# A change to a kernel

A Trainium2 kernel in Tile. Each change is traced through the code before it is run; then its result is given, and at the end why.

## The inputs

The reference program's inputs, by name, type and shape:

~~~text
x: float32 [6250, 128]
src: int32 [206250]
dst: int32 [206250]
edge_type_9: int32 [206250]
L0_gnn_W: float32 [128, 128]
L0_gnn_b: float32 [128]
L1_gnn_W_msg: float32 [128, 128]
L1_gnn_b_msg: float32 [128]
L1_gnn_edge_embed: float32 [9, 128]
L1_gnn_W_ih: float32 [384, 128]
L1_gnn_W_hh: float32 [384, 128]
L1_gnn_b_ih: float32 [384]
L1_gnn_b_hh: float32 [384]
~~~

## The kernel

This version passes the check below. Parts that the changes do not touch are left out, as marked.

~~~python
import itertools
from contextlib import ExitStack
import concourse.bass as bass
import concourse.tile as tile
from concourse import mybir
from concourse.bass import ds
from concourse.masks import make_identity
from concourse._compat import with_exitstack
F32 = mybir.dt.float32
BF16 = mybir.dt.bfloat16
F32R = mybir.dt.float32r
I32 = mybir.dt.int32
# ... lines 13 to 16 left out
PSUM = bass.MemoryType.PSUM
DRAM = bass.MemoryType.DRAM
P = 128
N = 6250
NB = 49
NP = NB * P
H = 128
TYPES = 9
E = 206250
GT = 16
NG = 101
NT = NG * GT
CB = 7
NCH = NB // CB
EPS = 1e-5
HALF = P // 2
WP = 125
WB = 25
# ... lines 35 to 41 stand in the diff
FRONT = [(0, P)] + [(d, DC) for d in range(P, NP, DC)]
HP = 7
# ... lines 44 to 53 stand in the diff
        bad_i[0:1, 0:1], min_val=0, max_val=1, skip_runtime_bounds_check_because="it is 0 or 1"
    )
    with tc.If(bad), ExitStack() as ctx:
        dram = ctx.enter_context(tc.tile_pool(name="g_dram", bufs=1, space=DRAM))
        one = ctx.enter_context(tc.tile_pool(name="g_one", bufs=1))
        psp = ctx.enter_context(tc.tile_pool(name="g_ps", bufs=1, space=PSUM))
        xg = dram.tile([NP, H], F32, name="xg")
        hg = dram.tile([NP, H], F32, name="hg")
        table = dram.tile([NP, H], F32, name="table_g")
        outg = dram.tile([NP, H], F32, name="outg")
        counts = dram.tile([NP, TYPES], F32, name="counts_g")
        ident = one.tile([P, P], F32, name="g_ident")
        make_identity(nc, ident)
        ones = one.tile([P, P], F32, name="g_ones")
        nc.vector.memset(ones, 1.0)
        eps = one.tile([P, 1], F32, name="g_eps")
        nc.vector.memset(eps, EPS)
        iota = one.tile([P, P], F32, name="g_iota")
        nc.gpsimd.iota(iota, pattern=[[1, P]], base=0, channel_multiplier=0,
                       allow_small_or_imprecise_dtypes=True)
        starts = one.tile([P, NB], F32, name="g_starts")
        nc.gpsimd.iota(starts, pattern=[[P, NB]], base=0, channel_multiplier=0,
                       allow_small_or_imprecise_dtypes=True)
        w0 = one.tile([P, H], F32, name="g_w0")
# ... lines 78 to 84 left out
        for to, of in (
            (w0, w0T),
# ... lines 87 to 89 left out
            (rows_b[:, : 3 * H], b_ih.unsqueeze(0)),
            (rows_b[:, 3 * H : 4 * H], b_hh[2 * H :].unsqueeze(0)),
            (rows_b[:, 4 * H :], b0.unsqueeze(0)),
            (bhh_row, b_hh[: 2 * H].unsqueeze(0)),
            (emb_sb, emb),
            (bmsg_sb, b_msg.partition_broadcast(TYPES)),
        ):
            nc.sync.dma_start(out=to, in_=of)
# ... lines 98 to 102 left out
        nc.sync.dma_start(out=xg[N:, :], in_=zero[: NP - N, :])
        deg = one.tile([P, NB], F32, name="g_deg")
# ... lines 105 to 111 left out
        hot_n = one.tile([P, GT, NB], F32, name="g_hot_n")
        def one_hot(to, values, n):
            nc.vector.tensor_tensor(
                to,
                values.unsqueeze(2).to_broadcast([P, GT, n]),
                iota[:, :n].unsqueeze(1).to_broadcast([P, GT, n]),
                ALU.is_equal,
            )
        with tc.For_i(0, NG) as g:
# ... lines 121 to 123 left out
            one_hot(hot, val, P)
            nc.vector.tensor_scalar(low_i, idx, 7, None, op0=ALU.logical_shift_right)
            nc.vector.tensor_copy(val, low_i)
            one_hot(hot_n, val, NB)
            ps = psp.tile([P, NB], F32, name="g_deg_ps")
            for j in range(GT):
                nc.tensor.matmul(ps, hot[:, j, :], hot_n[:, j, :], start=(j == 0), stop=(j == GT - 1))
            nc.vector.tensor_add(deg, deg, ps)
        norm = one.tile([P, NB], F32, name="g_norm")
        nc.vector.tensor_scalar(norm, deg, 1.0, None, op0=ALU.max)
        nc.scalar.activation(norm, norm, AF.Sqrt)
        nc.vector.reciprocal(norm, norm)
        xb = one.tile([P, H], F32, name="g_xb")
        f = one.tile([P, H], F32, name="g_f")
        st = one.tile([P, 6], F32, name="g_st")
        mv = one.tile([P, 2], F32, name="g_mv")
        rstd = one.tile([P, 1], F32, name="g_rstd")
        def layernorm():
            nc.vector.bn_stats(st, xb)
            nc.vector.bn_aggr(mv, st)
            nc.scalar.activation(rstd, mv[:, 1:2], AF.Sqrt, bias=eps)
            nc.vector.reciprocal(rstd, rstd)
            nc.vector.tensor_scalar(f, xb, mv[:, 0:1], 0.0, op0=ALU.subtract, op1=ALU.max)
# ... lines 147 to 153 left out
        acc = one.tile([P, P], F32, name="g_acc")
        tacc = one.tile([P, TYPES], F32, name="g_tacc")
        hot_t = one.tile([P, GT, TYPES], F32, name="g_hot_t")
        def sums_to(w, of, types):
# ... lines 158 to 160 left out
            with tc.For_i(0, NG) as g:
# ... lines 162 to 172 left out
                ps = psp.tile([P, P], F32, name="g_acc_ps")
# ... lines 174 to 176 left out
                if types:
                    nc.sync.dma_start(out=typ_i, in_=etype[:, ds(g * GT, GT)])
                    nc.vector.tensor_scalar(val, typ_i, 0.0, float(TYPES - 1), op0=ALU.max, op1=ALU.min)
                    one_hot(hot_t, val, TYPES)
# ... lines 181 to 184 left out
        with tc.For_i(0, NB) as w:
            sums_to(w, table, True)
            nc.sync.dma_start(out=counts[ds(w * P, P), :], in_=tacc)
            nc.scalar.activation(acc, acc, AF.Relu)
            ps = psp.tile([P, H], F32, name="g_l0_ps")
            nc.tensor.matmul(ps, ones[0:1, :], rows_b[:, 4 * H :], start=True, stop=False)
            nc.tensor.matmul(ps, acc, w0, start=False, stop=True)
            nc.sync.dma_start(out=xb, in_=xg[ds(w * P, P), :])
            nc.vector.tensor_add(xb, xb, ps)
# ... lines 194 to 202 left out
        with tc.For_i(0, NB) as w:
# ... lines 204 to 211 left out
            nc.tensor.matmul(pm, wmsg, acc, start=True, stop=False)
# ... lines 213 to 233 left out
def by_matrix(
# ... lines 235 to 242 left out
    b0: bass.AP,
# ... lines 244 to 251 left out
):
    nc = tc.nc
    full = NB - 1
    tail = N - full * P
    const = ctx.enter_context(tc.tile_pool(name="const", bufs=1))
    early = ctx.enter_context(ExitStack())
    dram = ctx.enter_context(tc.tile_pool(name="dram", bufs=1, space=DRAM))
    flat = dram.tile([NT + 1, 2 * 4 * HALF], I16, name="flat")
    types_d = dram.tile([SPL * TYPES, NP], BF16, name="types_d")
    adj_d = [dram.tile([P, NB, n], BF16, name=f"adj_d{c}") for c, (_, n) in enumerate(BACK)]
    ident = const.tile([P, P], F32, name="ident")
    make_identity(nc, ident)
    ident_b = const.tile([P, P], BF16, name="ident_b")
    nc.vector.tensor_copy(ident_b, ident)
    ones = const.tile([P, P], F32, name="ones")
    nc.vector.memset(ones, 1.0)
    eps = const.tile([P, 1], F32, name="eps")
    nc.vector.memset(eps, EPS)
    iota = const.tile([P, P + 1], BF16, name="iota")
    nc.gpsimd.iota(iota, pattern=[[1, P + 1]], base=0, channel_multiplier=0,
                   allow_small_or_imprecise_dtypes=True)
# ... lines 273 to 281 stand in the diff
    brz = const.tile([P, 2], F32, name="brz")
    emb_s = const.tile([2 * 32 + SPL * TYPES, H], BF16, name="emb_s")
    wsum_sb = const.tile([P, 3 * H], F32, name="wsum_sb")
    reach = const.tile([P, NB], F32, name="reach")
    leave = const.tile([P, NB, len(BACK)], F32, name="leave")
    once = early.enter_context(tc.tile_pool(name="once", bufs=1))
    lo_t = once.tile([P, NW, 2], BF16, name="lo_t")
    code_t = once.tile([P, NW, 2], BF16, name="code_t")
    for t in (lo_t, code_t):
        nc.vector.memset(t[:, WP * WB :, :], 0.0)
    hot = [early.enter_context(tc.tile_pool(name="hot_a", bufs=1))]
    turns = itertools.count()
    def one_hot(to, twice, of):
        n, m = to.shape[1:]
        nc.vector.tensor_tensor(
            to.rearrange("p j (k t) -> p j k t", t=2),
            twice.unsqueeze(2).to_broadcast([P, n, m // 2, 2]),
# ... lines 299 to 314 stand in the diff
            if next(steps, "end") == "end":
                return
    work = early.enter_context(tc.tile_pool(name="work", bufs=2, reuse_waits="tile"))
    adj_odd = early.enter_context(tc.tile_pool(name="adj_odd", bufs=1, reuse_waits="tile"))
    first_place = adj_odd.tile([P, NB, DC], BF16, name="adj").rearrange("p n d -> p (n d)")
    adj_first = first_place[:, : NB * P].rearrange("p (n d) -> p n d", d=P)
    with tc.tile_pool(name="pro", bufs=1) as pro, tc.manual_schedule(engines={mybir.EngineType.DVE}):
        look = ExitStack()
        raw = look.enter_context(tc.tile_pool(name="raw", bufs=1, side="right"))
        pps = look.enter_context(tc.tile_pool(name="turn_ps", bufs=6, space=PSUM))
        dps = look.enter_context(tc.tile_pool(name="row_ps", bufs=1, space=PSUM))
        heads = pro.tile([NG, GT], I32, name="heads")
        dst_i = raw.tile([P, NT], I32, name="dst_i")
        src_i = raw.tile([P, NT], I32, name="src_i")
# ... lines 329 to 333 left out
        nc.vector.memset(xs[:, full, :], 0.0)
        for c in range(NCH):
            lo, hi = c * CB, min((c + 1) * CB, full)
            nc.sync.dma_start(
                out=xs[:, lo:hi, :], in_=x[lo * P : hi * P, :].rearrange("(b p) f -> p b f", p=P)
            )
        nc.sync.dma_start(out=xs[:tail, full, :], in_=x[full * P : N, :])
        starts = raw.tile([NG, P], F32, name="starts")
        nc.gpsimd.iota(starts, pattern=[[2 * WB, P]], base=0, channel_multiplier=0,
                       allow_small_or_imprecise_dtypes=True)
        nodes = pro.tile([P, WB], F32, name="nodes")
        nc.gpsimd.iota(nodes, pattern=[[2, WB]], base=0, channel_multiplier=2 * WB,
# ... lines 346 to 349 left out
        nc.vector.tensor_tensor(
            less,
            heads.unsqueeze(2).to_broadcast([NG, GT, P]),
            starts.unsqueeze(1).to_broadcast([NG, GT, P]),
# ... lines 354 to 359 left out
        nc.vector.tensor_scalar(base, base_ps, 1.0, float(NT - SPAN + 1), op0=ALU.max, op1=ALU.min)
        nc.vector.tensor_scalar(base, base, -1.0, None, op0=ALU.add)
        base_i = pro.tile([P, 2], I32, name="base_i")
        for h in range(2):
            nc.vector.tensor_scalar(base_i[:, h : h + 1], base, float(h * HALF * NT), None, op0=ALU.add)
        span = pro.tile([P, 2, SPAN], I32, name="span")
        for h in range(2):
            nc.gpsimd.indirect_dma_start(
                out=span[:, h, :],
                out_offset=None,
                in_=dst.rearrange("p t -> (p t)").unsqueeze(1),
                in_offset=bass.IndirectOffsetOnAxis(ap=base_i[:, h : h + 1], axis=0),
            )
        nc.vector.tensor_scalar(base, base, 2.0, -1.0, op0=ALU.mult, op1=ALU.add)
        dst_f = raw.tile([P, NT], F32, name="dst_f")
        nc.scalar.copy(dst_f, dst_i)
# ... lines 376 to 378 left out
        nc.scalar.copy(low_b, low_i)
# ... lines 380 to 383 left out
        nc.vector.tensor_scalar(typ_b, typ_i, 0.0, float(TYPES - 1), op0=ALU.max, op1=ALU.min)
# ... lines 385 to 390 left out
        row = pro.tile([P, WB], F32, name="row")
        def search():
            nc.vector.tensor_tensor(
                is_less,
                span.rearrange("p h t -> p (h t)").unsqueeze(1).to_broadcast([P, WB, 2 * SPAN]),
                nodes.unsqueeze(2).to_broadcast([P, WB, 2 * SPAN]),
                ALU.is_lt,
            )
        def search_sums():
            nc.vector.tensor_reduce(row, is_less, AX.X, ALU.add)
            nc.vector.tensor_scalar(row, row, base, 0.0, op0=ALU.add, op1=ALU.max)
            nc.vector.tensor_scalar(row, row, float(4 * HALF), None, op0=ALU.mult)
        st = first_place.bitcast(F32)[:, NB * P - NB * 6 :].rearrange("p (b s) -> p b s", s=6)
        stats_left = iter(range(NB))
        def stats(n):
            for b in itertools.islice(stats_left, n):
                nc.vector.bn_stats(st[:, b, :], xs[:, b, :])
# ... lines 408 to 424 left out
        turned = raw.tile([P, NT // P + 1, 2, 4, HALF], I16, name="turned")
        for k0 in range(0, NT // P + 1, 4):
            k1 = min(k0 + 4, NT // P + 1)
            n = min(P, NT - k0 * P)
            for i, given in enumerate((dst_f, code_b, typ_b, low_b)):
                ps = pps.tile([P, 4, P], F32, name="turn")
                for k in range(k0, k1):
                    n = min(P, NT - k * P)
                    cols = slice(k * P, k * P + n)
                    nc.tensor.matmul(
                        ps[:n, k - k0, :],
                        given[:, cols],
                        ident if given is dst_f else ident_b,
# ... lines 438 to 440 left out
                to = turned[:n, k0:k1, :, i, :]
                halves = ps[:n, : k1 - k0, :].rearrange("p k (h j) -> p k h j", h=2)
                if i in (1, 2):
                    nc.vector.tensor_scalar(to, halves, 1.0, None, op0=ALU.add)
                else:
                    nc.scalar.copy(to, halves)
# ... lines 447 to 449 left out
                search()
            if k0 == 8:
                search_sums()
            if n == P:
                nc.sync.dma_start(
                    out=flat[k0 * P : k1 * P, :].rearrange("(k p) e -> p k e", p=P),
                    in_=turned[:, k0:k1].rearrange("p k h f e -> p k (h f e)"),
                )
            else:
                nc.sync.dma_start(out=flat[k0 * P : NT, :], in_=turned[:n, k0].rearrange("p h f e -> p (h f e)"))
        last_of_search()
        far = raw.tile([1, 4 * P], I16, name="far")
        nc.gpsimd.memset(far, -2.0)
        nc.sync.dma_start(out=flat[NT : NT + 1, :], in_=far)
# ... lines 464 to 472 stand in the diff
        wnd = look.enter_context(tc.tile_pool(name="wnd", bufs=2))
        pps = look.enter_context(tc.tile_pool(name="turn_ps", bufs=5, space=PSUM))
# ... lines 475 to 481 stand in the diff
        mine = [pro.tile([P, WB * ROWS, 2], I16, name=f"mine{d}") for d in range(2)]
        for d in range(2):
            nc.gpsimd.iota(mine[d].rearrange("p (b r) t -> p b r t", r=ROWS),
                           pattern=[[2 * WP, WB], [0, ROWS], [0, 2]], base=d, channel_multiplier=2,
                           allow_small_or_imprecise_dtypes=True)
        rows3 = SPL * TYPES
        both = 32 + rows3
        first_level = TYPES - LEVELS
        levels = pro.tile([P, LEVELS], F32, name="levels")
        nc.gpsimd.iota(levels, pattern=[[-2, LEVELS]], base=-2 * first_level - 1, channel_multiplier=0,
                       allow_small_or_imprecise_dtypes=True)
        nc.gpsimd.tensor_scalar(levels, levels, 0.5, None, op0=ALU.mult)
        sel = pro.tile([P, TYPES, both], BF16, name="sel")
        nc.gpsimd.memset(sel, 0.0)
        top = pro.tile([1, both], BF16, name="top")
        nc.gpsimd.memset(top, 0.0)
        for d in range(2):
            half = slice(d * HALF, (d + 1) * HALF)
            for k in range(TYPES):
                at = 32 * d + k
                last = at + 2 * TYPES + 1
                nc.gpsimd.memset(sel[half, k, at:last:TYPES], 1.0 if k < first_level else 0.5)
                if k > first_level:
                    nc.gpsimd.memset(sel[half, k, at - 1 : last - 1 : TYPES], -0.5)
            nc.gpsimd.memset(top[:, 32 * d + TYPES - 1 : 32 * d + rows3 : TYPES], float(HALF // 2))
        ones_b = pro.tile([TYPES, GB * WP], BF16, name="ones_b")
        nc.gpsimd.memset(ones_b, 1.0)
        counts_p = look.enter_context(tc.tile_pool(name="counts_p", bufs=1, side="right"))
        counts = counts_p.tile([rows3, NW, 2], BF16, name="counts")
        nc.gpsimd.memset(counts[:, WP * WB :, :], 0.0)
        stats(NB)
        mean = once.tile([P, NB], F32, name="mean")
        apart = pro.tile([P, NB], F32, name="apart")
        dev = once.tile([P, NB], F32, name="dev")
        nc.vector.tensor_sub(apart, st[:, :, 1], st[:, :, 4])
        nc.vector.tensor_add(dev, st[:, :, 2], st[:, :, 5])
        nc.vector.tensor_mul(apart, apart, apart)
        nc.vector.scalar_tensor_tensor(dev, apart, float(H // 4), dev, op0=ALU.mult, op1=ALU.add)
        nc.vector.tensor_scalar(dev, dev, 1.0 / H, EPS, op0=ALU.mult, op1=ALU.add)
        nc.vector.tensor_add(mean, st[:, :, 1], st[:, :, 4])
        nc.vector.tensor_add(brz, bih[:, :2], bhh[:, :2])
        sizes = (H, 3 * H, H, H, P + TYPES, 3 * H, SPL * 3 * H // 2)
        ends = list(itertools.accumulate(sizes, initial=NB * P // 2))
# ... lines 525 to 532 stand in the diff
        nc.scalar.dma_start(out=bmsg_f, in_=b_msg.partition_broadcast(TYPES))
        turn_ps = tps.tile([P, 512], F32, name="sums")
        nc.tensor.transpose(turn_ps[:, :P], wmsg_f, ident)
        for i, given in enumerate((emb_f, bmsg_f)):
            nc.tensor.matmul(
                turn_ps[:, P : P + TYPES], given, ident[:TYPES, :TYPES], start=(i == 0), stop=(i == 1)
            )
        nc.scalar.copy(turned_w, turn_ps[:, : P + TYPES])
        both_ps = [tps.tile([P, 512], F32, name="sums") for _ in range(2)]
# ... lines 542 to 548 stand in the diff
        def fetch(b0_, nb):
            got = wnd.tile([P, GB, ROWS, 4, HALF], I16, name="got")
            for b in range(nb):
                nc.gpsimd.indirect_dma_start(
                    out=got[:, b].rearrange("p r f j -> p (r f j)"),
                    out_offset=None,
                    in_=edges_flat,
                    in_offset=bass.IndirectOffsetOnAxis(ap=row_i[:, b0_ + b : b0_ + b + 1], axis=0),
                )
            typ_of[b0_] = wnd.tile([P, GB * WP], BF16, name="typ")
            w0_ = b0_ * WP
# ... lines 560 to 566 stand in the diff
                    inside[:, d, :n].rearrange("p a (j t) -> p a j t", t=2),
                    g[:, :, 0, :].rearrange("p a (j t) -> p a j t", t=2),
                    mine[d][:, b0_ * ROWS : b0_ * ROWS + n].unsqueeze(2).to_broadcast([P, n, HALF // 2, 2]),
                    ALU.is_equal,
                )
            for d in range(2):
                nc.vector.tensor_tensor(
                    fields[:, :n, :, d, :],
                    g[:, :, 1:, :],
                    inside[:, d, :n].unsqueeze(2).to_broadcast([P, n, 3, HALF]),
                    ALU.mult,
                )
            for i in (1, 0, 2):
                for b in range(nb):
                    for r in range(ROWS):
                        nc.tensor.matmul(
                            turns_[i][:, b, :],
                            fields[:, b * ROWS + r, i].rearrange("p d j -> p (d j)"),
                            ident_b,
                            start=(r == 0),
                            stop=(r == ROWS - 1),
                        )
            for i in (1, 0, 2):
                ws = turns_[i][:, :nb, :WP]
                if i == 1:
                    nc.scalar.copy(typ_of[b0_][:, : nb * WP].rearrange("j (b p) -> j b p", p=WP), ws)
                else:
                    to = (code_t, None, lo_t)[i][:, w0_ : w0_ + nb * WP, :]
                    nc.scalar.copy(
                        to.rearrange("j (b p) t -> j b p t", p=WP), ws.unsqueeze(3).to_broadcast([P, nb, WP, 2])
                    )
        def count(b0_, nb):
            n = nb * WP
            typ = typ_of.pop(b0_)[:, :n]
            sums_t = tps.tile([P, 512], F32, name="sums")
            for k in range(TYPES):
                if k < first_level:
                    m = wnd.tile([P, GB * WP], BF16, name="m_dve", bufs=6)
                    nc.vector.tensor_scalar(m[:, :n], typ, float(1 + k), None, op0=ALU.is_equal)
                else:
                    m = wnd.tile([P, GB * WP], BF16, name="m_act", bufs=4)
                    nc.scalar.activation(m[:, :n], typ, AF.Sign, bias=levels[:, k - first_level : k - first_level + 1])
                nc.tensor.matmul(sums_t[:both, :n], sel[:, k, :], m[:, :n], start=(k == 0), stop=False)
            nc.tensor.matmul(sums_t[:both, :n], top, ones_b[:1, :n], start=False, stop=True)
            for d in (0, 1):
                nc.scalar.copy(counts[:, b0_ * WP : b0_ * WP + n, d], sums_t[32 * d : 32 * d + rows3, :n])
        def degrees(c):
            blocks = slice(c * CB, (c + 1) * CB)
            deg = dps.tile([P, CB], F32, name="deg")
            for k in range(CB):
                w = (c * CB + k) * P // 2
# ... lines 618 to 624 left out
            nc.vector.scalar_tensor_tensor(
                scale[:, blocks], deg, 1.0, dev[:, blocks], op0=ALU.max, op1=ALU.mult
            )
            nc.vector.tensor_copy(reach[:, blocks], deg)
            nc.scalar.activation(scale[:, blocks], scale[:, blocks], AF.Sqrt)
        scale = once.tile([P, NB], F32, name="scale")
        shift_ = once.tile([P, NB], F32, name="shift_")
        f_of = {}
        def rows_of(c):
            blocks = slice(c * CB, (c + 1) * CB)
            nc.vector.reciprocal(scale[:, blocks], scale[:, blocks])
            nc.vector.scalar_tensor_tensor(
                shift_[:, blocks], mean[:, blocks], -0.5, scale[:, blocks], op0=ALU.mult, op1=ALU.mult
            )
            if c < NCH - 2:
                f_of[c] = wnd.tile([P, CB, H], F32, name="f1", bufs=1)
            else:
                place = wnd.tile([P, GB * ROWS, 3, 2, HALF], BF16, name="fields")
                place = place.rearrange("p a f d j -> p (a f d j)")[:, : 2 * CB * H]
                f_of[c] = place.bitcast(F32).rearrange("p (b f) -> p b f", f=H)
            for k in range(CB):
                b = c * CB + k
                to, of, by, add = f_of[c][:, k, :], xs[:, b, :], scale[:, b : b + 1], shift_[:, b : b + 1]
                if c >= NCH - 3:
                    nc.scalar.activation(to, of, AF.Identity, bias=add, scale=by)
                else:
                    nc.vector.tensor_scalar(to, of, by, add, op0=ALU.mult, op1=ALU.add)
# ... lines 652 to 665 stand in the diff
            fetch(*groups[i])
            if i >= 1:
                count(*groups[i - 1])
            if i >= 3:
                rows_of(i - 3)
                terms_of(i - 3)
        for s in range(SPL):
            nc.gpsimd.tensor_copy(terms[:, s, :], rest)
            if s + 1 < SPL:
# ... lines 675 to 681 stand in the diff
        degrees(NCH - 2)
# ... lines 683 to 689 stand in the diff
        nc.sync.dma_start(out=types_d, in_=counts.rearrange("p w d -> p (w d)"))
        look.close()
    accp = ctx.enter_context(tc.tile_pool(name="acc_ps", bufs=2, space=PSUM, reuse_waits="tile"))
    def sums(nd, tables, pieces_of):
        acc = accp.tile([P, 512], F32, name="acc")
        twice = nd == P
        def steps():
            for q, tab in enumerate(tables):
                a = pieces_of(q)
                for i in range(HP):
                    for s in range(tab.shape[1]):
                        nc.tensor.matmul(
                            acc[:, : 2 * P].rearrange("f (t n) -> f t n", t=2) if twice else acc[:, :nd],
                            tab[:, s, i, :],
                            a[:, i, :P].unsqueeze(1).to_broadcast([P, 2, P]) if twice else a[:, i, :nd],
                            start=(q == 0 and i == 0 and s == 0),
                            stop=(q == len(tables) - 1 and i == HP - 1 and s == tab.shape[1] - 1),
                        )
                        yield
# ... lines 709 to 831 stand in the diff
        name="tab2b", bufs=1, reuse_waits="tile"
    ) as tab2b, tc.tile_pool(name="f2_p", bufs=2, reuse_waits="tile") as f2p, tc.tile_pool(
        name="back", bufs=4, reuse_waits="tile"
    ) as backp, tc.tile_pool(name="gru", bufs=2, reuse_waits="tile") as gru, tc.tile_pool(name="wide", bufs=3, side="right", reuse_waits="tile") as wide, tc.tile_pool(
        name="gate_ps", bufs=1, space=PSUM
    ) as gps:
        whh_sb = gru_a.tile([P, 3 * H], F32, name="whh_sb", bufs=1)
        tab2 = [
            (tab2a if c < NCH - 2 else tab2b).tile([P, 2, CB, H], F32R, name=f"tab2_{c}") for c in range(NCH)
        ]
        for c in range(NCH):
            f = f2p.tile([P, CB, H], F32, name="f2")
            for k in range(CB):
                b = c * CB + k
                nc.scalar.activation(f[:, k, :], xs[:, b, :], AF.Relu, bias=sh[:, b : b + 1], scale=rstd[:, b : b + 1])
            nc.vector.tensor_copy(tab2[c][:, 0], f)
            nc.vector.tensor_tensor(tab2[c][:, 1], f, tab2[c][:, 0].bitcast(F32), ALU.subtract)
        nc.scalar.dma_start(out=whh_sb, in_=whhT)
        def second_layer(d0, nd, acc):
            nb = nd // P
            b0_ = d0 // P
            types = gru_a.tile([2 * 32 + SPL * TYPES, 512], BF16, name="types")
            for g in range(3):
                nc.sync.dma_start(
                    out=types[32 * g : 32 * g + SPL * TYPES, :nd], in_=types_d[:, d0 : d0 + nd]
                )
            h = gru_a.tile([P, 4, H], F32, name="h", bufs=1)
            for q in sorted({(b0_ + k) // CB for k in range(nb)}):
                lo, hi = max(b0_, q * CB), min(b0_ + nb, (q + 1) * CB)
                part = tab2[q][:, :, lo - q * CB : hi - q * CB, :].bitcast(F32)
                nc.vector.tensor_add(h[:, lo - b0_ : hi - b0_, :], part[:, 0], part[:, 1])
            yield
            hT_ps = gps.tile([P, 512], F32, name="tr", bufs=2)
            for k in range(nb):
                nc.tensor.transpose(hT_ps[:, k * P : (k + 1) * P], h[:, k, :], ident)
            hT = gru_a.tile([P, 512], F32, name="hT")
            nc.vector.tensor_copy(hT[:, :nd], hT_ps[:, :nd])
            yield
            gates = [gps.tile([P, 512], F32, name=f"gate{g}") for g in range(4)]
            for g, ps in ((0, gates[0]), (1, gates[1]), (2, gates[3])):
                nc.tensor.matmul(
                    ps[:, :nd], whh_sb[:, g * H : (g + 1) * H], hT[:, :nd], start=True, stop=(g == 2)
                )
            yield
            sum_sb = gru_a.tile([P, 512], F32, name="sum_sb")
            nc.scalar.copy(sum_sb[:, :nd], acc[:, :nd])
            yield
            for g, ps in enumerate(gates[:3]):
                rows = slice(32 * g, 32 * g + SPL * TYPES)
                nc.tensor.matmul(ps[:, :nd], emb_s[rows, :], types[rows, :nd], start=(g == 2), stop=False)
            for g, ps in enumerate(gates[:3]):
                nc.tensor.matmul(
                    ps[:, :nd], wsum_sb[:, g * H : (g + 1) * H], sum_sb[:, :nd], start=False, stop=True
# ... lines 885 to 887 left out
            nc.scalar.activation(r[:, :nd], gates[0][:, :nd], AF.Sigmoid, bias=brz[:, 0:1])
            nc.scalar.activation(z[:, :nd], gates[1][:, :nd], AF.Sigmoid, bias=brz[:, 1:2])
            n = gru.tile([P, 512], F32, name="ng")
            nc.vector.scalar_tensor_tensor(
                n[:, :nd], gates[3][:, :nd], bhh[:, 2:3], r[:, :nd], op0=ALU.add, op1=ALU.mult
            )
            nc.vector.tensor_add(n[:, :nd], n[:, :nd], gates[2][:, :nd])
            nc.scalar.activation(n[:, :nd], n[:, :nd], AF.Tanh, bias=bih[:, 2:3])
            o = gru.tile([P, 512], F32, name="og")
            nc.vector.tensor_sub(o[:, :nd], hT[:, :nd], n[:, :nd])
            nc.vector.tensor_mul(o[:, :nd], o[:, :nd], z[:, :nd])
            nc.vector.tensor_add(o[:, :nd], o[:, :nd], n[:, :nd])
            yield
            o_ps = gps.tile([P, 512], F32, name="tr", bufs=2)
            for k in range(nb):
                nc.tensor.transpose(o_ps[:, k * P : (k + 1) * P], o[:, k * P : (k + 1) * P], ident)
            res = gru.tile([P, 4, H], F32, name="res")
            nc.vector.tensor_add(
                res[:, :nb, :], xs[:, b0_ : b0_ + nb, :], o_ps[:, :nd].rearrange("p (b f) -> p b f", f=H)
            )
            whole = min(b0_ + nb, full) - b0_
            if whole > 0:
                nc.sync.dma_start(
                    out=out[b0_ * P : (b0_ + whole) * P, :].rearrange("(b p) f -> p b f", p=P),
                    in_=res[:, :whole, :],
                )
            if whole < nb:
                nc.sync.dma_start(out=out[full * P : N, :], in_=res[:tail, whole, :])
        def row_sums(q, c, piece):
            nc.vector.tensor_reduce(leave[:, q * HP : (q + 1) * HP, c], piece, AX.X, ALU.add)
        stages = 6
        before = None
        for c, (d0, nd) in enumerate(BACK):
            pieces = {}
            if 0 <= c - 2 < NB // HP:
                again = backp.tile([P, HP, 512], BF16, name="piece")
# ... lines 924 to 930 left out
                    pieces[q] = wide.tile([P, HP, 512], F32R, name="wide")
# ... lines 932 to 944 left out
            acc, steps = sums(nd, tab2, block)
            after = second_layer(d0, nd, acc)
            ends = spread(NB * 2, stages + 1)
# ... lines 948 to 953 left out
            before = after
# ... lines 955 to 967 left out
def gnn_kernel(tc, *args):
    with tc.tile_pool(name="bad", bufs=1) as pool:
# ... lines 970 to 972 left out
def kernel(**inputs):
# ... lines 974 to 985 left out
    given = {
# ... lines 987 to 1002 left out
    for name, a in given.items():
        arrays[f"in_{name}_dram"] = a
        args.append(nc.dram_tensor(f"in_{name}_dram", a.shape, mybir.dt.from_np(a.dtype), kind="ExternalInput").ap())
    args.append(nc.dram_tensor("out_0_dram", (N, H), F32, kind="ExternalOutput").ap())
# ... lines 1007 to 1010 left out
~~~

## The check

Each version is built for the chip and then run in the instruction-level simulator with its race detector on. The run must end, and the outputs must be finite and agree with the reference within bounds. A version can fail by a data race, a semaphore race, a deadlock, NaN or inf, wrong values, a read of memory that it has not written, or a refusal by the build. The simulator fills memory that was never written with NaN and refuses most reads of bytes that still belong to an earlier tile. Tile gives a tile its slot at its first write; tiles of one tag take their slots in the order in which the code first writes them, while other ready work may be reordered; a deadlock over slots is found when the kernel is built.

## Change 1, to the kernel above

~~~diff
--- before.py
+++ after.py
@@ -35,7 +35,6 @@
 ROWS = 3
 GB = 4
 NW = NP // 2
-TW = 32
 SPAN = 32
 CODES = NB + 1
 DC = 2 * P
@@ -44,10 +43,14 @@
 SPL = 3
 LEVELS = 4
 BY_ACT = (0, 2, 4, 6)
-NARROW = 1
+EV = 30
 BACK = [(0, 3 * P)] + [(d, min(4 * P, NP - d)) for d in range(3 * P, NP, 4 * P)]
 def spread(n, k):
     return [n * (i + 1) // k for i in range(k)]
+def runs():
+    made = [[(c, at, min(EV, n - at)) for at in range(0, n, EV)] for c, (_, n) in enumerate(FRONT)]
+    rest = [ev for evs in made[1:] for ev in evs]
+    return [made[0][:2], made[0][2:]] + [rest[i : i + 2] for i in range(0, len(rest), 2)]
 def general(tc, bad_i, x, src, dst, etype, w0T, b0, wmsgT, b_msg, emb, wihT, whhT, b_ih, b_hh, out):
     nc = tc.nc
     bad = nc.values_load(
@@ -273,9 +276,12 @@
     iota_1 = const.tile([P, P], BF16, name="iota_1")
     nc.vector.tensor_copy(iota_1, iota[:, 1:])
     xs = const.tile([P, NB, H], F32, name="xs")
+    st2 = const.tile([P, NB, 6], F32, name="st2")
     rstd = const.tile([P, NB], F32, name="rstd")
     sh = const.tile([P, NB], F32, name="sh")
-    b0_b = const.tile([P, H], F32, name="b0_b")
+    b0_s = const.tile([SPL, H], BF16, name="b0_s")
+    ones_s = const.tile([SPL, P], BF16, name="ones_s")
+    nc.vector.memset(ones_s, 1.0)
     w0_sb = const.tile([P, H], F32, name="w0_sb")
     bih = const.tile([P, 3], F32, name="bih")
     bhh = const.tile([P, 3], F32, name="bhh")
@@ -299,16 +305,21 @@
             of[:, :m].rearrange("p (k t) -> p k t", t=2).unsqueeze(1).to_broadcast([P, n, m // 2, 2]),
             ALU.is_equal,
         )
-    def hots(w0, place=None):
+    RUNS = runs()
+    windows = list(itertools.accumulate((sum(ev[2] for ev in evs) // 2 for evs in RUNS), initial=0))
+    TW = max(hi - lo for lo, hi in zip(windows[2:], windows[3:]))
+    def hots(k, place=None):
+        w0, w1 = windows[k : k + 2]
+        n = w1 - w0
         if place is None:
             pool = hot[next(turns) % 2]
             hot_l = pool.tile([P, TW, P], BF16, name="hot_l")
             hot_c = pool.tile([P, TW, CODES], BF16, name="hot_c")
         else:
-            hot_l = place[:, : TW * P].rearrange("p (t n) -> p t n", n=P)
-            hot_c = place[:, TW * P : TW * (P + CODES)].rearrange("p (t n) -> p t n", n=CODES)
-        one_hot(hot_l, lo_t[:, w0 : w0 + TW, :], iota)
-        one_hot(hot_c, code_t[:, w0 : w0 + TW, :], iota_1)
+            hot_l = place[:, : n * P].rearrange("p (t n) -> p t n", n=P)
+            hot_c = place[:, n * P : n * (P + CODES)].rearrange("p (t n) -> p t n", n=CODES)
+        one_hot(hot_l[:, :n], lo_t[:, w0:w1, :], iota)
+        one_hot(hot_c[:, :n], code_t[:, w0:w1, :], iota_1)
         return hot_l, hot_c
     def run(steps, n):
         for _ in range(n):
@@ -464,9 +475,7 @@
         look.close()
         tab1_p = early.enter_context(tc.tile_pool(name="tab1_p", bufs=1, side="right"))
         tab1 = [
-            tab1_p.tile([P, SPL, CB, H], BF16, name=f"tab1_{q}")
-            if q < NARROW
-            else tab1_p.tile([P, 2, CB, H], F32R, name=f"tab1_{q}")
+            tab1_p.tile([P, 2, CB, H], F32R, name=f"tab1_{q}")
             for q in range(NCH)
         ]
         look = ExitStack()
@@ -475,7 +484,6 @@
         tps = look.enter_context(tc.tile_pool(name="sums_ps", bufs=2, space=PSUM))
         dps = look.enter_context(tc.tile_pool(name="deg_ps", bufs=1, space=PSUM))
         nc.sync.dma_start(out=w0_sb, in_=w0T)
-        nc.sync.dma_start(out=b0_b, in_=b0.partition_broadcast(P))
         for g in range(3):
             nc.sync.dma_start(out=bih[:, g : g + 1], in_=b_ih[g * H : (g + 1) * H].unsqueeze(1))
             nc.sync.dma_start(out=bhh[:, g : g + 1], in_=b_hh[g * H : (g + 1) * H].unsqueeze(1))
@@ -525,8 +533,8 @@
         wmsg_f, wih_f, emb_f, bmsg_f, turned_w, rest, terms = (
             first_place.bitcast(F32)[:, lo:hi] for lo, hi in zip(ends, ends[1:])
         )
-        emb_f, bmsg_f, rest = emb_f[:TYPES, :], bmsg_f[:TYPES, :], rest[:TYPES, :]
-        terms = terms[:TYPES, :].bitcast(BF16).rearrange("t (s n) -> t s n", s=SPL)
+        emb_f, bmsg_f, rest = emb_f[:TYPES, :], bmsg_f[:TYPES, :], rest[: TYPES + 1, :]
+        terms = terms[: TYPES + 1, :].bitcast(BF16).rearrange("t (s n) -> t s n", s=SPL)
         nc.scalar.dma_start(out=wmsg_f, in_=wmsgT)
         nc.scalar.dma_start(out=wih_f, in_=wihT)
         nc.scalar.dma_start(out=emb_f, in_=emb)
@@ -542,7 +550,9 @@
         nc.tensor.matmul(both_ps[0][:, : 3 * H], turned_w[:, :P], wih_f, start=True, stop=True)
         nc.tensor.matmul(both_ps[1][:TYPES, : 3 * H], turned_w[:, P:], wih_f, start=True, stop=True)
         nc.scalar.copy(wsum_sb, both_ps[0][:, : 3 * H])
-        nc.scalar.copy(rest, both_ps[1][:TYPES, : 3 * H])
+        nc.scalar.copy(rest[:TYPES, :], both_ps[1][:TYPES, : 3 * H])
+        for g in range(3):
+            nc.sync.dma_start(out=rest[TYPES : TYPES + 1, g * H : (g + 1) * H], in_=b0.unsqueeze(0))
         edges_flat = flat.rearrange("t e -> (t e)").unsqueeze(1)
         groups = [(b, min(GB, WB - b)) for b in range(0, WB, GB)]
         typ_of = {}
@@ -560,7 +570,8 @@
             turns_ = {i: pps.tile([P, 4, P], F32, name="turn") for i in (1, 0, 2)}
             n = nb * ROWS
             g = got[:, :nb].rearrange("p b r f j -> p (b r) f j")
-            inside = wnd.tile([P, 2, GB * ROWS, HALF], BF16, name="inside", bufs=1)
+            inside = first_place[:, 2 * NB * (P - 6) - 2 * GB * ROWS * HALF : 2 * NB * (P - 6)]
+            inside = inside.rearrange("p (d a j) -> p d a j", d=2, j=HALF)
             fields = wnd.tile([P, GB * ROWS, 3, 2, HALF], BF16, name="fields")
             for d in range(2):
                 nc.vector.tensor_tensor(
@@ -652,14 +663,9 @@
         def terms_of(c):
             f, tab = f_of.pop(c), tab1[c]
             nc.vector.tensor_scalar(tab[:, 0], f, 0.0, None, op0=ALU.max)
-            if c < NARROW:
-                nc.vector.scalar_tensor_tensor(f, f, 0.0, tab[:, 0], op0=ALU.max, op1=ALU.subtract)
-                nc.vector.tensor_copy(tab[:, 1], f)
-                nc.vector.tensor_tensor(tab[:, 2], f, tab[:, 1], ALU.subtract)
-            else:
-                nc.vector.scalar_tensor_tensor(
-                    tab[:, 1], f, 0.0, tab[:, 0].bitcast(F32), op0=ALU.max, op1=ALU.subtract
-                )
+            nc.vector.scalar_tensor_tensor(
+                tab[:, 1], f, 0.0, tab[:, 0].bitcast(F32), op0=ALU.max, op1=ALU.subtract
+            )
         for i in range(NCH):
             if i >= 3:
                 degrees(i - 3)
@@ -675,7 +681,8 @@
                 nc.gpsimd.tensor_sub(rest, rest, terms[:, s, :])
             for g in range(3):
                 at = 32 * g + s * TYPES
-                nc.sync.dma_start(out=emb_s[at : at + TYPES, :], in_=terms[:, s, g * H : (g + 1) * H])
+                nc.sync.dma_start(out=emb_s[at : at + TYPES, :], in_=terms[:TYPES, s, g * H : (g + 1) * H])
+            nc.sync.dma_start(out=b0_s[s : s + 1, :], in_=terms[TYPES : TYPES + 1, s, :H])
         degrees(NCH - 3)
         count(*groups[NCH - 1])
         rows_of(NCH - 3)
@@ -683,7 +690,7 @@
         early_hots = [hots(0)]
         rows_of(NCH - 2)
         degrees(NCH - 1)
-        early_hots.append(hots(TW, first_place[:, NB * P :]))
+        early_hots.append(hots(1, first_place[:, NB * P :]))
         rows_of(NCH - 1)
         for c in (NCH - 3, NCH - 2, NCH - 1):
             terms_of(c)
@@ -709,123 +716,138 @@
         return acc, steps()
     hot.append(early.enter_context(tc.tile_pool(name="hot_b", bufs=1)))
     with tc.tile_pool(name="adj_even", bufs=1, reuse_waits="tile") as adj_even, tc.tile_pool(
-        name="wide1", bufs=3, reuse_waits="tile"
+        name="wide1", bufs=4, reuse_waits="tile"
     ) as wide1p, tc.tile_pool(
-        name="ev_ps", bufs=3, space=PSUM, reuse_waits="tile"
+        name="ev_ps", bufs=2, space=PSUM, reuse_waits="tile"
     ) as evp, tc.manual_schedule(
         engines={mybir.EngineType.PE, mybir.EngineType.Activation, mybir.EngineType.DVE}
     ):
-        def build(adj, batch, parts):
-            hot_l, hot_c = batch
+        def build(k):
+            hot_l, hot_c = ready.pop(k)
+            t = 0
             made = []
-            for part in parts:
-                ps = evp.tile([P, 2, 512], F32, name="ev")
-                for j in range(8):
-                    t = part * 8 + j
-                    for d in range(2):
-                        half = slice(d * HALF, (d + 1) * HALF)
-                        nc.tensor.matmul(
-                            ps[:, d, j * NB : (j + 1) * NB],
-                            hot_l[half, t, :],
-                            hot_c[half, t, :NB],
-                            start=True,
-                            stop=True,
-                        )
-                made.append((part, ps))
-            for part, ps in made:
+            for c, at, n in RUNS[k]:
+                banks = 3 if n % 3 == 0 else 2
+                ps = evp.tile([P, 3, 512], F32, name="ev")
+                for d in range(n):
+                    half = slice(d % 2 * HALF, (d % 2 + 1) * HALF)
+                    slot = d // banks
+                    nc.tensor.matmul(
+                        ps[:, d % banks, slot * NB : (slot + 1) * NB],
+                        hot_l[half, t + d // 2, :],
+                        hot_c[half, t + d // 2, :NB],
+                        start=True,
+                        stop=True,
+                    )
+                t += n // 2
+                made.append((c, at, n, banks, ps))
+            for c, at, n, banks, ps in made:
+                if c not in adjs:
+                    adjs[c] = (adj_even if c % 2 else adj_odd).tile([P, NB, DC], BF16, name="adj")
                 nc.scalar.copy(
-                    adj[:, :, part * 16 : (part + 1) * 16].rearrange("p n (j d) -> p n j d", d=2),
-                    ps[:, :, : 8 * NB].rearrange("p d (j n) -> p n j d", n=NB),
-                )
+                    adjs[c][:, :, at : at + n].rearrange("p n (j d) -> p n j d", d=banks),
+                    ps[:, :banks, : n // banks * NB].rearrange("p d (j n) -> p n j d", n=NB),
+                )
+        def blocks_of(c):
+            d0, nd = FRONT[c]
+            return slice(d0 // P, (d0 + nd) // P)
         def first_layer(c, acc):
             d0, nd = FRONT[c]
             nb = nd // P
-            blocks = slice(d0 // P, d0 // P + nb)
             r = work.tile([P, DC], F32, name="rl", bufs=1)
             nc.scalar.activation(r[:, :nd], acc[:, :nd], AF.Relu)
             yield
             ps = acc[:, DC : 2 * DC].rearrange("p (b f) -> p b f", f=H)
+            nc.tensor.matmul(
+                ps[:, :nb], ones_s, b0_s.unsqueeze(1).to_broadcast([SPL, nb, H]), start=True, stop=False
+            )
             for k in range(nb):
-                nc.tensor.matmul(ps[:, k, :], r[:, k * P : (k + 1) * P], w0_sb, start=True, stop=True)
+                nc.tensor.matmul(
+                    ps[:, k, :], r[:, k * P : (k + 1) * P], w0_sb, start=False, stop=(k == nb - 1)
+                )
             yield
-            x2 = xs[:, blocks, :]
-            y = work.tile([P, DC // P, H], F32, name="y", bufs=1)
-            nc.vector.tensor_tensor(y[:, :nb], ps[:, :nb], b0_b.unsqueeze(1).to_broadcast([P, nb, H]), ALU.add)
-            nc.vector.tensor_add(x2, x2, y[:, :nb])
+            x2 = xs[:, blocks_of(c), :]
+            nc.vector.tensor_add(x2, x2, ps[:, :nb])
+            for k in range(nb):
+                nc.vector.bn_stats(st2[:, d0 // P + k, :], x2[:, k, :])
+        def norm(blocks=None):
+            if blocks is None:
+                return
+            part = st2[:, blocks, :]
+            m, v = sh[:, blocks], rstd[:, blocks]
+            nc.vector.tensor_sub(m, part[:, :, 1], part[:, :, 4])
+            nc.vector.tensor_add(v, part[:, :, 2], part[:, :, 5])
+            nc.vector.tensor_mul(m, m, m)
+            nc.vector.scalar_tensor_tensor(v, m, float(H // 4), v, op0=ALU.mult, op1=ALU.add)
+            nc.vector.tensor_add(m, part[:, :, 1], part[:, :, 4])
             yield
-            st = work.tile([P, DC // P, 6], F32, name="st2")
-            mv = work.tile([P, DC // P, 2], F32, name="mv2", bufs=3)
-            for k in range(nb):
-                nc.vector.bn_stats(st[:, k, :], x2[:, k, :])
-                nc.vector.bn_aggr(mv[:, k, :], st[:, k, :])
+            nc.scalar.activation(v, v, AF.Sqrt, bias=eps, scale=1.0 / H)
             yield
-            nc.scalar.activation(rstd[:, blocks], mv[:, :nb, 1], AF.Sqrt, bias=eps)
-            nc.vector.reciprocal(rstd[:, blocks], rstd[:, blocks])
-            nc.vector.scalar_tensor_tensor(
-                sh[:, blocks], mv[:, :nb, 0], -1.0, rstd[:, blocks], op0=ALU.mult, op1=ALU.mult
-            )
-        RUN = 32
-        cast_at = {0: (1, 2), 2: (3,), 3: (4,), 4: (5,), 5: (6,)}
-        TOTAL = (NARROW * SPL + (NCH - NARROW) * 2) * HP
-        ROUNDS = DC // RUN
-        batches = [d // 2 for d in range(0, NP, 2 * TW)]
-        ready = early_hots
-        made = len(ready)
-        adjs = {}
-        before, late = None, iter(())
+            nc.vector.reciprocal(v, v)
+            nc.vector.scalar_tensor_tensor(m, m, -0.5, v, op0=ALU.mult, op1=ALU.mult)
         NC = len(FRONT)
-        for c in range(NC + 1):
-            d0, nd = FRONT[c] if c < NC else (NP, 0)
-            acc, steps = None, iter(())
-            wide = {}
-            if c > 0:
-                done = adjs.pop(c - 1)
-                n = FRONT[c - 1][1]
-                acc, steps = sums(
-                    n, tab1, lambda q, done=done, wide=wide: wide[q] if q >= NARROW else done[:, q * HP : (q + 1) * HP]
-                )
-            if c < NC:
-                adjs[c] = (adj_even if c % 2 else adj_odd).tile([P, NB, DC], BF16, name="adj") if c > 0 else adj_first
-            rounds = nd // RUN if c < NC else ROUNDS
-            ends = spread(TOTAL, rounds)
-            def cast(q):
-                wide[q] = wide1p.tile([P, HP, DC], F32R, name="wide1")
-                make = nc.scalar.copy if (q - NARROW) % 2 == 0 else nc.vector.tensor_copy
-                make(wide[q][:, :, :n], done[:, q * HP : (q + 1) * HP, :n])
-            for r in range(rounds):
-                casts = cast_at.get(r, ()) if c > 0 else ()
-                for q in casts:
-                    if r == 0:
-                        cast(q)
-                if c < NC:
-                    at = d0 + r * RUN
-                    per = 2 * TW // RUN
-                    if at % (2 * TW) == 0 and made < len(batches) and len(ready) < 2:
-                        ready.append(hots(batches[made]))
-                        made += 1
-                    o = r // per * 2 * TW
-                    first = r % per * (RUN // 16)
-                    build(adjs[c][:, :, o : o + 2 * TW], ready[0], range(first, first + RUN // 16))
-                    if r % per == per - 1:
-                        ready.pop(0)
-                for q in casts:
-                    if r > 0:
-                        cast(q)
-                if before is not None and r in (0, 2, 3, 6):
-                    run(before, 1)
-                if r == 2:
-                    run(late, 1)
-                run(steps, ends[r] - (ends[r - 1] if r else 0))
-            run(steps, TOTAL)
-            late = before if before is not None else iter(())
-            before = first_layer(c - 1, acc) if acc is not None else None
-            if c < NC:
-                for to, (b0_, n_) in zip(adj_d, BACK):
-                    lo, hi = max(b0_, d0), min(b0_ + n_, d0 + nd)
-                    if lo < hi:
-                        nc.sync.dma_start(out=to[:, :, lo - b0_ : hi - b0_], in_=adjs[c][:, :, lo - d0 : hi - d0])
-        run(late, 1)
-        run(before, 5)
+        EACH = NCH * 2 * HP
+        per = 9 / 4
+        begin = [2.5 + 2 * per * c for c in range(NC + 1)]
+        done_at = {c: max(k for k, evs in enumerate(RUNS) if any(ev[0] == c for ev in evs)) for c in range(NC)}
+        first_at = {c: min(k for k, evs in enumerate(RUNS) if any(ev[0] == c for ev in evs)) for c in range(NC)}
+        cast_at = {}
+        for c in range(NC):
+            for q in range(NCH):
+                k = int(begin[c] + 2 * per * q / NCH) - 1
+                assert k >= done_at[c] and (c + 2 >= NC or k < first_at[c + 2])
+                cast_at.setdefault(k, []).append((c, q))
+        SLOTS = int(begin[NC]) + 1
+        ready = dict(enumerate(early_hots))
+        adjs = {0: adj_first}
+        wides = {c: {} for c in range(NC)}
+        marks = [8, 16, NC - 3, NC - 1]
+        starts = [0, *(blocks_of(c).stop for c in marks)]
+        normed = {c: [slice(*starts[i : i + 2]) for i in range(len(marks)) if marks[i] == c] for c in range(NC)}
+        under_way = []
+        def products():
+            for c, (_, n) in enumerate(FRONT):
+                acc, steps = sums(n, tab1, lambda q, w=wides[c]: w[q])
+                for i, _ in enumerate(steps):
+                    if i == EACH - 1:
+                        under_way.append(itertools.chain(first_layer(c, acc), norm(*normed[c])))
+                    yield
+        def cast(c, q):
+            n = FRONT[c][1]
+            w = wides[c][q] = wide1p.tile([P, HP, DC], F32R, name="wide1")
+            a = adjs[c][:, q * HP : (q + 1) * HP, :n]
+            mine = HP - 2 if q == 0 else HP if q % 2 == 0 else 0
+            if mine:
+                nc.vector.tensor_copy(w[:, :mine, :n], a[:, :mine])
+            if mine < HP:
+                nc.scalar.copy(w[:, mine:, :n], a[:, mine:])
+        def store(c):
+            d0, nd = FRONT[c]
+            for to, (b0_, n_) in zip(adj_d, BACK):
+                lo, hi = max(b0_, d0), min(b0_ + n_, d0 + nd)
+                if lo < hi:
+                    nc.sync.dma_start(out=to[:, :, lo - b0_ : hi - b0_], in_=adjs[c][:, :, lo - d0 : hi - d0])
+        flow = products()
+        given = 0
+        for k in range(SLOTS):
+            if 1 <= k and k + 1 < len(RUNS):
+                ready[k + 1] = hots(k + 1)
+            if k < len(RUNS):
+                build(k)
+            for c in range(NC):
+                if done_at[c] == k:
+                    store(c)
+            for c, q in cast_at.get(k, ()):
+                cast(c, q)
+            for f in list(under_way):
+                if next(f, "end") == "end":
+                    under_way.remove(f)
+            upto = min(NC * EACH, max(0, round(EACH * (k + 1 - begin[0]) / (2 * per))))
+            run(flow, upto - given)
+            given = upto
+        for f in under_way:
+            for _ in f:
+                pass
     early.close()
     early_p = tc.tile_pool(name="tab2a", bufs=1, reuse_waits="tile")
     with early_p as tab2a, tc.tile_pool(name="gru_a", bufs=2, reuse_waits="tile") as gru_a, tc.tile_pool(
~~~

### Trace

1. Hunks in order.
- `TW`, `NARROW` dropped; `EV = 30` and `runs()` added.
- New const tiles `st2`, `b0_s` [3,128] BF16, `ones_s`; `b0_b` removed.
- `hots(k)` slices `lo_t`, `code_t` by `windows`; local `TW`.
- `tab1` all F32R with 2 terms.
- `rest`, `terms` gain partition 9, filled from `b0`; `b0_s` comes from `terms`.
- `inside` moves into `first_place`.
- `early_hots` uses `hots(1, ...)`.
- `wide1` bufs 3 to 4; `ev` becomes [P,3,512], bufs 2; `build` rewritten.
- `first_layer` seeds the bias by matmul; `norm` is new; the main loop becomes a slot schedule.

2. Runs and windows. DC = 256, so FRONT has (0,128) plus 24 chunks; NC = 25. Chunk 0 gives events 30,30,30,30,8; RUNS[0] holds 60 nodes, RUNS[1] holds 68. Later chunks give 8×30+16, nine events; 216 events make 108 runs, len(RUNS) = 110. `windows` = 0, 30, 64, 94, …, 3136 = NW. TW over runs 2 onward is 30. Run 0 has n = 30, inside the pool tile. Run 1 has n = 34 in `first_place[:, 6272:]`: 34×178 = 6052 ≤ 6272 elements. Every event size is even, so `t += n // 2` is exact.

3. Asserts. Chunk c holds rest events 9(c−1) to 9c−1, run = 2 + index//2. begin[c] = 2.5 + 4.5c.
- c = 0: q = 0 gives k = int(2.5)−1 = 1 = done_at[0]; q = 6 gives int(6.357)−1 = 5 < first_at[2] = 6.
- c = 1: k = 6, done_at = 2+4 = 6; q = 6 gives 9 < first_at[3] = 11.
- c = 2: k = 10, done_at = 2+8 = 10; q = 6 gives 14 < first_at[4] = 15.
- c = 24: k = 109 = done_at.
The pattern repeats every two chunks, so the asserts hold. They also put every cast and store of `adjs[c]` before the first write of `adjs[c+2]` in the one-slot pools. The run-1 hots live in `first_place` and are consumed at slot 1, before slot 6.

4. Row tiles and PSUM banks in `build`. Node d uses `half = d % 2` and bank `d % banks`. With n = 16 or 8, banks = 2 and each half keeps its own bank. With n = 30, banks = 3:
- d = 0: partitions 0–63, bank 0, columns 0–48.
- d = 1: partitions 64–127, bank 1.
- d = 2: partitions 0–63, bank 2.
- d = 3: partitions 64–127, bank 0, columns 49–97.
So bank 0 is written by d = 0 from row tile 0 and by d = 3 from row tile 64, both over all 128 output partitions, since `hot_l[half, t, :]` has 128 columns. Does anything keep the two apart? The Trainium skill, "TensorE: Matmul & The Clock Gate", says matmuls start and end in program order but those on different row groups run concurrently, starting a few nanoseconds apart. End order therefore does not mean d = 0 has finished before d = 3 starts. One argument for safety: d = 2 shares d = 0's row group and d = 3 follows d = 1 in its own, so d = 0 may have streamed out by then. That is timing; the Trainium skill does not say it is a guarantee. The Trainium skill, "PSUM — Partial Sum Buffer", says different row tiles cannot access one bank at once, that software must synchronise them, and that such writes raise a collision at four or more columns; here each has 49. The writes go into one tile `ps`, in disjoint columns, on one engine, where Tile gives two TensorE writes queue order only. No printed line adds a wait. The old code tied bank `d` to half `d`; that separation is gone. The same pairing recurs at d = 1/4, 2/5, up to 26/29, in every 30-node event, beginning with `build(0)`. This suspicion stays open and leads to a bank conflict.

5. Values in `build`. Each matmul is start and stop alone, so cleared bits harm nothing. Ten slots × 49 = 490 ≤ 512 columns. The copy maps node j×banks + d to bank d, slot j, matching `d % banks`, `d // banks`. PSUM total: 2×3 + 2 for `acc` = 8 banks. Both events of a run are allocated before either copy; two slots suffice, and run 1's third event waits on the first copy, which ACT can issue without it.

6. Run 1's third event, checked further. PE order: event 1, 2, then 3 waiting for slot release. ACT order: copy 1 needs only event 1. No cycle forms.

7. `inside` aliasing. Its BF16 range is 11956−1536 = 10420 to 11956, F32 5210 to 5978. `ends` runs 3136, 3264, 3648, 3776, 3904, 4041, 4425, 5001; `terms` stops at 5001 < 5210. `st` is written as `[:, NB*P − NB*6:]`, F32 5978 onward, exactly where `inside` ends. The run-1 hots (BF16 6272–12324) overwrite these ranges after the last `fetch` and the `terms` loop, inside one tracked tile.

8. Bias path. `rest` partition 9 is fully written by three DMAs of 128 columns. GpSimd `tensor_copy(terms[:, s, :], rest)` covers partitions 0–9, starting at 0. `b0_s` rows 0–2 arrive by BF16-to-BF16 DMA, no cast. In `first_layer` the start matmul writes all nb×128 columns on 128 partitions, setting their bits; the `w0_sb` matmuls add. The start clears bits of the whole `acc` bank, but the sums group is complete and `r` is already evacuated by the Relu one slot earlier.

9. Is the last step of a chunk issued before `first_layer`? EACH = 98 = 7×7×2 steps; at i = 97 the matmul precedes the yield. The final `upto` at k = 115 is capped at 2450. `acc` of c+2 reuses c's slot 4.5 slots after c ends, while c's three stages take three.

10. Casts against use. After slot k, 21.8×(k−1.5) steps are given. Chunk 0 casts fall at k = 1,2,2,3,4,4,5. Slot 2 gives 11 steps (q = 0), slot 3 gives 33 (q ≤ 2), slot 5 gives 76 (q ≤ 5); `w[q]` exists each time. The fifth `wide1` tile (q = 4, slot 4) needs q = 0 released, done by step 14 in slot 3. At slot 4 q = 5 needs q = 1, done by step 28 ≤ 33. Slot 5, q = 6 needs q = 2, step 42 ≤ 54. Chunk 1 q = 0 at slot 6 needs q = 3, step 56 ≤ 76. No slot deadlock.

11. `norm`. marks 8, 16, 22, 24 give starts 0, 17, 33, 45, 49, covering all blocks after their `bn_stats`. The formula matches `dev`: Sqrt(v/H + eps), and `-0.5` halves the summed means. SBUF: `wide1` grows 7168 bytes and `tab1_0` 1792, against freed `inside`, `y`, and smaller hots; the total cannot be formed from the printed lines.

12. Weighing. Indices, asserts, aliasing and slots close. The open fault is step 4: two row tiles writing one PSUM bank, unsynchronised, in the very first `build`. SBUF space is a lesser, possible risk. The version is expected to fail on a PSUM bank conflict.

Verdict before the run: it fails with a data race (chance of passing: 35 in 100).

### Result

The version failed with a data race.

~~~text
PsumBankConflict: PSUM bank conflict (core 0): PE WRITE(ev_1293) and the earlier PE WRITE(ev_1293) both use PSUM bank 2, partitions 0-31, and nothing orders them: the earlier instruction is PE instruction #824 and engine PE is only synchronized with PE instructions through #808. PSUM collision: two Tensor Engine matmuls from different row tiles (stationary operands at SBUF partitions 0 and 64, tiling mode 64x128) write the same PSUM bank quadrant (partitions 0-127 and 0-127) without ordering. The PE array runs different row tiles of one tiling mode concurrently; on trn2 this is NRT error 1004 (PSUM_COLLISION) at 4 or more fp32 columns per matmul and silently wrong sums at 1-2 columns.
Prior Instruction I-1294 :  PE Matmult wait:S[DVE_49]>=213 out=[dt.float32@ev_1293_set:[[1536, 128], [1, 49]]] in=[dt.bfloat16@hot_c_1226_set:[[1500, 64], [1, 49]], dt.bfloat16@hot_l_1225_set:[[3840, 64], [1, 128]]] start_tensor_calc=True stop_tensor_calc=True tile_size=(64, 128) tile_position=(0, 0) ldweights=False 
Current Instruction I-1297 :  PE Matmult out=[dt.float32@ev_1293_set+49:[[1536, 128], [1, 49]]] in=[dt.bfloat16@hot_c_1226_set+96050:[[1500, 64], [1, 49]], dt.bfloat16@hot_l_1225_set+245888:[[3840, 64], [1, 128]]] start_tensor_calc=True stop_tensor_calc=True tile_size=(64, 128) tile_position=(64, 0) ldweights=False 
~~~

## Trying a fix

Step 4 found it: I-1294 at tile position (0, 0) is d = 0, and I-1297 at (64, 0) is d = 3, writing `ev_1293` 49 columns further in PSUM bank 2. Each bank needs one parity; at ten slots per bank, two banks hold 20 nodes.

~~~diff
--- before.py
+++ after.py
@@ -44,5 +44,5 @@
 LEVELS = 4
 BY_ACT = (0, 2, 4, 6)
-EV = 30
+EV = 20
 BACK = [(0, 3 * P)] + [(d, min(4 * P, NP - d)) for d in range(3 * P, NP, 4 * P)]
 def spread(n, k):
@@ -51,5 +51,5 @@
     made = [[(c, at, min(EV, n - at)) for at in range(0, n, EV)] for c, (_, n) in enumerate(FRONT)]
     rest = [ev for evs in made[1:] for ev in evs]
-    return [made[0][:2], made[0][2:]] + [rest[i : i + 2] for i in range(0, len(rest), 2)]
+    return [made[0][:3], made[0][3:]] + [rest[i : i + 3] for i in range(0, len(rest), 3)]
 def general(tc, bad_i, x, src, dst, etype, w0T, b0, wmsgT, b_msg, emb, wihT, whhT, b_ih, b_hh, out):
     nc = tc.nc
@@ -719,5 +719,5 @@
         name="wide1", bufs=4, reuse_waits="tile"
     ) as wide1p, tc.tile_pool(
-        name="ev_ps", bufs=2, space=PSUM, reuse_waits="tile"
+        name="ev_ps", bufs=3, space=PSUM, reuse_waits="tile"
     ) as evp, tc.manual_schedule(
         engines={mybir.EngineType.PE, mybir.EngineType.Activation, mybir.EngineType.DVE}
@@ -728,6 +728,6 @@
             made = []
             for c, at, n in RUNS[k]:
-                banks = 3 if n % 3 == 0 else 2
-                ps = evp.tile([P, 3, 512], F32, name="ev")
+                banks = 2
+                ps = evp.tile([P, banks, 512], F32, name="ev")
                 for d in range(n):
                     half = slice(d % 2 * HALF, (d % 2 + 1) * HALF)
@@ -788,6 +788,6 @@
         NC = len(FRONT)
         EACH = NCH * 2 * HP
-        per = 9 / 4
-        begin = [2.5 + 2 * per * c for c in range(NC + 1)]
+        per = 13 / 6
+        begin = [2.75 + 2 * per * c for c in range(NC + 1)]
         done_at = {c: max(k for k, evs in enumerate(RUNS) if any(ev[0] == c for ev in evs)) for c in range(NC)}
         first_at = {c: min(k for k, evs in enumerate(RUNS) if any(ev[0] == c for ev in evs)) for c in range(NC)}
~~~

With two banks, `d % banks` equals the row half, so no bank mixes row tiles. Three two-bank tiles keep the eight-bank total. Three events per run keep windows 0, 30, 64 and `TW` at 30; 312 later events make 104 runs. Starting at 2.75 satisfies the cast asserts for all three residues of `c`. Run 1's fourth event can take the first copy's slot. Never-simulated later lines, such as the bias group's single stop, remain the main risk. Chance of passing: 82 in 100.

The patched version passed the check.

The pass confirms that, with two banks, each bank keeps one row tile, and that the last group, casts and slots hold in the simulator; the patched version was not run on a chip. It cures the fault by placement, with no added wait. It gives up the 30-node events: a 60-node run now takes three copies, not two, and a 256-node chunk thirteen, not nine. The 2.75 start and the regrouping were not tested separately. No other printed line needs this mend.

## Why change 1 failed

Two TensorE matmuls from different row tiles of one tiling mode must not write the same bank × quadrant unless software orders them; the Trainium skill ("PSUM — Partial Sum Buffer") gives this rule. Tile adds nothing beyond queue order here. Before the change, `ps[:, d, j * NB : (j + 1) * NB]` gave each half its own bank.

On a chip. By that page, overlapping 49-column writes raise error 1004 (not run).

The trace in hindsight. Step 4 decided it and holds: it named the pair that the message reports. Its "bank 0" is the index inside `ps`; the message's bank is the physical one.

The failing run got as far as `build(0)`, so the build had accepted the asserts of step 3, the slots of steps 6 and 10, and the SBUF space that step 11 could not total from the printed lines. The patched version ran to the end and passed with the aliasing of step 7, the bias path of step 8 and the `norm` formula of step 11 unchanged. Its runs and start time differ, so the run and slot counts of steps 2, 3, 9 and 10 are those of the failing version. No second fault showed.

To carry over. When matmuls alternate between row tiles (here 64-partition operand halves) and a change alters the formula that picks the PSUM bank, tabulate bank against row tile for the first several indices. With `d % banks` and `d % 2` halves, any odd bank count puts both row tiles into one bank once there are more matmuls than banks, and queue order on TensorE does not separate them.
